# A change to a kernel

A Trainium2 kernel in raw Bass. Each change is traced through the code before it is run; then its result is given, and at the end why.

## The inputs

From the reference program:

~~~python
kernel_name = 'mk_seq_preln_d2_jaxref_r8_29e18d'
~~~

The reference program's inputs, by name, type and shape:

~~~text
L0_attn_x: float32 [8, 512, 128]
L0_attn_Wd_q_w: float32 [128, 64]
L0_attn_Wd_q_b: float32 [64]
L0_attn_Wu_q_w: float32 [64, 128]
L0_attn_Wu_q_b: float32 [128]
L0_attn_Wq_r_w: float32 [64, 128]
L0_attn_Wq_r_b: float32 [128]
L0_attn_Wk_r_w: float32 [128, 128]
L0_attn_Wk_r_b: float32 [128]
L0_attn_Wd_kv_w: float32 [128, 64]
L0_attn_Wd_kv_b: float32 [64]
L0_attn_Wu_k_w: float32 [64, 128]
L0_attn_Wu_k_b: float32 [128]
L0_attn_Wu_v_w: float32 [64, 128]
L0_attn_Wu_v_b: float32 [128]
L0_attn_Wo_w: float32 [128, 128]
L0_attn_Wo_b: float32 [128]
L0_ffn_gate_w: float32 [8, 128]
L0_ffn_gate_bias: float32 [8]
L0_ffn_w1: float32 [8, 128, 128]
L0_ffn_w3: float32 [8, 128, 128]
L0_ffn_w2: float32 [8, 128, 128]
L0_ffn_sw1: float32 [256, 128]
L0_ffn_sw3: float32 [256, 128]
L0_ffn_sw2: float32 [128, 256]
L1_attn_w_qkv: float32 [192, 128]
L1_attn_w_proj: float32 [128, 128]
L1_attn_q_gain: float32 [16]
L1_ffn_gate_w: float32 [6, 128]
L1_ffn_gate_b: float32 [6]
L1_ffn_ew1: float32 [6, 128, 128]
L1_ffn_ew2: float32 [6, 128, 128]
L1_ffn_ew3: float32 [6, 128, 128]
L1_ffn_fc1: float32 [128, 128]
L1_ffn_fc2: float32 [128, 128]
L1_ffn_fc3: float32 [128, 128]
~~~

## The kernel

This version passes the check below. Parts that the changes do not touch are left out, as marked.

~~~python
from contextlib import ExitStack
import numpy as np
import concourse.bass as bass
from concourse import mybir
F32 = mybir.dt.float32
F16 = mybir.dt.float16
BF16 = mybir.dt.bfloat16
I32 = mybir.dt.int32
ALU = mybir.AluOpType
ACT = mybir.ActivationFunctionType
AX = mybir.AxisListType.X
RMAX = bass.bass_isa.ReduceOp.max
P = 128
BATCH, SEQ = 8, 512
NT = SEQ // P
HEADS, HD = 16, 8
GROUPS = 4
GH = HEADS // GROUPS
KV1 = 4
VW = 32
VH = HD + 1
EXPERTS = (8, 6)
SHARED = (2, 1)
TOTAL = tuple(e + s for e, s in zip(EXPERTS, SHARED))
SCORE_SCALE = (1.0 / float(np.sqrt(np.float32(HEADS + 64 + 64))), 1.0 / float(np.sqrt(np.float32(HD))))
SAFE = 60.0
WS = 256.0
GS = 16384.0
LN_EPS = 1e-5
RMS_EPS = float(np.finfo(np.float32).eps)
MAGIC = float(0x5F3759DF)
FAR = -1e30
# ... lines 33 to 38 stand in the diff
         14: "a_value", 16: "a_rope_q", 18: "a_query", 19: "a_split_q", 23: "a_norms", 27: "a_heads",
         30: "a_flag", 31: "a_shift"},
        {3: "a_stats", 5: "a_norm", 7: "a_turn", 9: "a_qkv", 11: "a_square", 13: "a_rms", 15: "a_rope", 17: "a_gain",
         18: "a_transpose a_split_k a_split_q", 23: "a_norms", 27: "a_heads", 30: "a_flag", 31: "a_shift"}),
    gather=(
# ... lines 44 to 46 left out
        {2: "f_out01", 4: "f_out23", 6: "f_turn f_rms", 8: "f_project", 9: "f_stats", 11: "f_norm", 13: "f_split",
         15: "f_logits f_scores", 19: "f_choose0", 20: "f_choose1", 22: "f_choose2", 24: "f_gT",
         26: "f_gate0", 28: "f_gate1", 30: "f_gate2"}),
    experts=(dict.fromkeys((1, 4, 7, 10, 13, 16, 19, 22, 25, 28), "x"),
             dict.fromkeys((1, 5, 9, 13, 17, 21, 25), "x")))
# ... lines 52 to 58 stand in the diff
    ctx = ExitStack()
    with ctx:
        def sb(name, shape, dt=F32):
            return ctx.enter_context(nc.sbuf_tensor(name, shape, dt))
        ident = sb("ident", [P, P])
        ident16 = sb("ident16", [P, P], F16)
        blockones = sb("blockones", [P, P], BF16)
        headmask = sb("headmask", [P, 2 * GH])
        causal = sb("causal", [P, P])
        place = sb("place", [P, 2, 4 * 8])
        cosT = sb("cosT", [P, SEQ])
        sinT = sb("sinT", [P, SEQ])
        cos1 = sb("cos1", [P, NT, HD])
        sin1 = sb("sin1", [P, NT, HD])
        w_ct = sb("w_ct", [P, P])
        w_q = sb("w_q", [P, 3, P])
        w_k = sb("w_k", [P, 2, P])
        w_ckv = sb("w_ckv", [P, 2, P])
        w_o = sb("w_o", [P, P])
        bcol = sb("bcol", [P, 8])
        bv_row = sb("bv_row", [P, P])
        bo_row = sb("bo_row", [P, P])
        gb_row = sb("gb_row", [P, 2, 8])
        gain_row = sb("gain_row", [P, P])
        tern = sb("tern", [P, 5 * 64])
        up_hi = sb("up_hi", [P, sum(TOTAL) * 2 * P], F16)
        up_lo = sb("up_lo", [P, sum(TOTAL) * 2 * P], F16)
        down = sb("down", [P, sum(TOTAL) * P])
        gw_hi = sb("gw_hi", [P, 2 * 8], F16)
        gw_lo = sb("gw_lo", [P, 2 * 8], F16)
        gsel = sb("gsel", [P, 8, P], F16)
# ... lines 90 to 108 left out
        k_head = sb("k_head", [P, GH, 6 * SEQ], F16)
        vals = [sb(f"vals{n}", [P, NT, HEADS * VH + VW]) for n in range(2)]
        prob = sb("prob", [P, 3, GH, SEQ])
        o_sb = sb("o_sb", [P, GROUPS, SEQ])
# ... lines 113 to 119 left out
        smax = sb("smax", [P, SEQ])
        norms = sb("norms", [P, 4])
# ... lines 122 to 128 left out
        f_s = sb("f_s", [P, 4, 8])
        f_xn = sb("f_xn", [P, NT, P])
        f_hi = [sb(f"f_hi{l}", [P, SEQ], F16) for l in range(2)]
        f_lo = [sb(f"f_lo{l}", [P, SEQ], F16) for l in range(2)]
# ... lines 133 to 146 stand in the diff
                         hi_made=(2, 2), squares_made=(2, 2), lo_made=(2, 0), keys_placed=(192, 192),
                         queries_placed=(192, 192), shift_cleared=(1, 1), heads_masked=(1, 1), bound_made=(1, 1),
                         bound_spread=(1, 1), flag_made=(1, 1), maxima_full=(65, 65), maxima_read=(65, 65)),
            gather=dict(mix_normed=(1, 1), mix_hi_made=(1, 1), router_exp=(1, 1), gates_made=(1, 1)),
            experts=dict(tanh_made=TOTAL, hidden_gated=EXPERTS, down_added=TOTAL),
            end=dict(sum_copied=(1, 1), x_stored=(16, 16)))
        STAGE_OF = {name: stage for stage, names in COUNTS.items() for name in names}
# ... lines 154 to 237 stand in the diff
            nc.gpsimd.sem_clear(range(all_sems[0], all_sems[-1] + 1))
# ... lines 239 to 245 stand in the diff
        def tile(buf, i):
            return buf[:, i * P:(i + 1) * P]
        def pieces(slot):
# ... lines 249 to 255 stand in the diff
                            experts += name == "x"
                halves.append(now)
            assert slot["experts"] is None or experts == TOTAL[slot["experts"]]
            return halves
        def run(numbers, later):
            slots = [slot_of(n) for n in numbers]
            plan = [pieces(slot) for slot in slots]
            order = [(i, p) for i, halves in enumerate(plan) for half in halves for p in half]
            def part(i, stage):
                return (numbers[i] - LAG[stage]) % 2
            def rows(i, stage, of):
                n = (numbers[i] - LAG[stage]) % BATCH + later
                return of[bass.ds(n, 1)].rearrange("a (t p) d -> p (a t) d", p=P)
            def at(name, i, k=1):
                stage = STAGE_OF[name]
                per = COUNTS[stage][name]
                assert 1 <= k <= per[slots[i][stage]], (name, i, k)
                return sum(per[s[stage]] for s in slots[:i] if s[stage] is not None) + k
            def use(bank, i, name, k=0):
                n = 0
                for j, (what, kk) in order:
                    n += bank in USES.get(what, "")
                    if (j, what, kk) == (i, name, k):
                        return n
                raise AssertionError((bank, i, name, k))
            with nc.Block() as block:
                @block.sync
                def _(sp):
                    for i, s in enumerate(slots):
                        layer = s["prepare"]
                        if layer is not None:
                            places = PLACES[part(i, "prepare")]
                            if i:
                                sp.wait_ge(sems["att_normed"], at("att_normed", i - 1))
# ... lines 290 to 295 stand in the diff
                        if layer is not None:
                            sp.wait_ge(sems["hi_made"], at("hi_made", i, 1))
                            for p0 in (0, 32):
                                for g in range(GROUPS):
                                    sp.dma_start(k_st[p0:p0 + 32, g, :], khi[32 * g:32 * g + 32, :])\
                                        .then_inc(sems["keys_placed"], 16)
                            if layer:
                                sp.wait_ge(a_read, use("A", i, "a_transpose"))
                            else:
                                sp.wait_ge(sems["lo_made"], at("lo_made", i, 1))
                            for g in range(GROUPS):
                                sp.dma_start(k_st[64:96, g, :], klo[32 * g:32 * g + 32, :])\
                                    .then_inc(sems["keys_placed"], 16)
                            sp.wait_ge(sems["hi_made"], at("hi_made", i, 2))
                            if s["rounds"] is not None:
                                sp.wait_ge(sems["scores_full"], at("scores_full", i, 4 * NT))
                            for p0 in (0, 64):
                                for g in range(GROUPS):
                                    sp.dma_start(q_st[p0:p0 + 32, places[g], :], qhi[32 * g:32 * g + 32, :])\
                                        .then_inc(sems["queries_placed"], 16)
                            if layer:
                                sp.wait_ge(b_read, use("B", i, "a_transpose"))
                            else:
                                sp.wait_ge(sems["lo_made"], at("lo_made", i, 2))
                            for g in range(GROUPS):
                                sp.dma_start(q_st[32:64, places[g], :], qlo[32 * g:32 * g + 32, :])\
                                    .then_inc(sems["queries_placed"], 16)
                    ends = [i for i, s in enumerate(slots) if s["end"] is not None]
                    if ends:
                        sp.wait_ge(sems["x_stored"], at("x_stored", ends[-1], 16))
                @block.gpsimd
                def _(pool):
# ... lines 328 to 334 left out
                    def keep_residual(i, layer):
# ... lines 336 to 339 left out
                        if layer == 0:
                            nc.gpsimd.tensor_tensor(keep[:], x_in[:], bo_row[:, None, :].to_broadcast([P, NT, P]),
                                                    ALU.add).then_inc(sems["resid_kept"], 1)
                        else:
                            nc.gpsimd.tensor_copy(keep[:], x_in[:]).then_inc(sems["resid_kept"], 1)
                    def clear_shift(i, layer):
# ... lines 346 to 355 left out
                        own = PLACES[part(i, "prepare")][2]
                        nc.gpsimd.memset(q_st[96:128, own:own + 2, :], 0.0).then_inc(sems["shift_cleared"], 1)
                        pool.wait_ge(sems["shift_cleared"], at("shift_cleared", i))
                    def spread_bound(i):
                        pool.wait_ge(sems["bound_made"], at("bound_made", i))
                        nc.gpsimd.partition_all_reduce(norms[:, 3:4], norms[:, 2:3], P, RMAX).then_inc(sems["bound_spread"], 1)
                    def gate_expert(i, layer, k):
                        e = k - SHARED[layer]
                        if e < 0:
                            return
                        pool.wait_ge(b_read, use("B", i, "x", k))
                        if k >= 2:
                            pool.wait_ge(sems["down_added"], at("down_added", i, k - 1))
# ... lines 369 to 374 stand in the diff
                            if s["rounds"] == 1:
                                mask(i, half // 2, half % 2)
                                masked[0] = half + 1
                            for name, k in plan[i][half]:
                                if name == "a_query" or name == "a_gain":
                                    clear_shift(i, s["prepare"])
                                elif name == ("a_latent" if s["prepare"] == 0 else "a_qkv"):
                                    keep_residual(i, s["prepare"])
                                elif name == "a_norms":
                                    spread_bound(i)
                                elif name == "x":
                                    gate_expert(i, s["experts"], k)
                @block.scalar
                def _(act):
# ... lines 389 to 398 left out
                    def turn_norm(i):
                        act.wait_ge(b_full, use("B", i, "a_turn"))
                        A(xnT[:], ps[:, BB, :], ACT.Copy).then_inc(b_read, 1)
                    def latent(i):
                        act.wait_ge(a_full, use("A", i, "a_latent"))
                        A(ctT[:], ps[:, AB, :], ACT.Identity, bias=bcol[:, 0:1]).then_inc(a_read, 1)
# ... lines 405 to 412 left out
                    def split(i, layer, n):
# ... lines 414 to 418 left out
                        else:
                            act.wait_ge((a_full, b_full)[n], use("AB"[n], i, "a_transpose"))
# ... lines 421 to 424 left out
                    def turn_out(i):
                        act.wait_ge(a_full, use("A", i, "f_turn"))
                        A(yT[:], ps[:, AB, :], ACT.Copy).then_inc(a_read, 1)
                    def mix_hi(i, layer):
                        act.wait_ge(a_full, use("A", i, "f_split"))
                        A(f_hi[part(i, "gather")][:], ps[:, AB, :], ACT.Copy).then_inc(sems["mix_hi_made"], 1)
# ... lines 431 to 435 left out
                    def turn_gates(i):
                        act.wait_ge(a_full, use("A", i, "f_gT"))
                        A(gT[:], ps[:, AB, :], ACT.Copy).then_inc(a_read, 1)
                    def spread_gates(i, layer, name):
                        for half, (bank, full, read) in enumerate(((AB, a_full, a_read), (BB, b_full, b_read))):
                            act.wait_ge(full, use("AB"[half], i, name))
                            e = 2 * int(name[-1]) + half
                            other = slots[i]["experts"]
                            if other is not None and e < EXPERTS[other]:
                                act.wait_ge(sems["hidden_gated"], at("hidden_gated", i, e + 1))
                            A(gate[:, e, :], ps[:, bank, :], ACT.Copy, scale=1.0 / GS)\
                                .then_inc(read, 1)
                    def expert(i, layer, k):
                        act.wait_ge(a_full, use("A", i, "x", k))
                        if k >= 2:
                            act.wait_ge(a_read, use("A", i, "x", k - 2))
                        A(th[:, k % 2, :], ps[:, AB, :], ACT.Tanh, scale=0.5 / WS).then_inc(sems["tanh_made"], 1)
                    def copy_sum(i):
# ... lines 454 to 459 stand in the diff
                                exponentials(i, s["rounds"], j // 2, j % 2)
                            for name, k in plan[i][j]:
                                if name == "a_turn":
                                    turn_norm(i)
# ... lines 464 to 467 left out
                                elif name in ("a_split_k", "a_split_q"):
                                    split(i, s["prepare"], 0 if name == "a_split_k" else 1)
                                elif name == "f_turn":
                                    turn_out(i)
                                elif name == "f_split":
                                    mix_hi(i, s["gather"])
                                elif name == "f_scores":
                                    router_exp(i, s["gather"])
# ... lines 476 to 484 left out
                def _(dve):
                    done = [0]
                    def step(ins):
                        done[0] += 1
                        ins.then_inc(sems["dve_step"], 1)
                    def settle():
                        dve.wait_ge(sems["dve_step"], done[0])
                    def link(ins):
                        step(ins)
                        settle()
# ... lines 495 to 511 left out
                    def norm_apply(src, dst, mv, s, name):
                        rsqrt(s[:, 0, 0:NT], s[:, 1, 0:NT], s[:, 2, 0:NT])
                        link(V.scalar_tensor_tensor(s[:, 3, 0:NT], mv[:, :, 0], -1.0, s[:, 1, 0:NT], ALU.mult, ALU.mult))
                        for b in range(NT):
                            last = V.tensor_scalar(dst[:, b, :], src[:, b, :], s[:, 1, b:b + 1], s[:, 3, b:b + 1],
                                                   ALU.mult, ALU.add)
                        last.then_inc(sems[name], 1)
                    def rope_parts(i, name, cols):
                        dve.wait_ge(a_full, use("A", i, name))
                        V.scalar_tensor_tensor(ropeA[:, 0:SEQ], ps[:, AB, :], bcol[:, cols[0]:cols[0] + 1], cosT[:],
                                               ALU.add, ALU.mult).then_inc(a_read, 1)
                        dve.wait_ge(b_full, use("B", i, name))
                        V.scalar_tensor_tensor(ropeB[:, 0:SEQ], ps[:, BB, :], bcol[:, cols[1]:cols[1] + 1], sinT[:],
                                               ALU.add, ALU.mult).then_inc(b_read, 1)
                        dve.wait_ge(b_read, use("B", i, name))
                    def rope_sum(i, name, col, dst, made):
                        dve.wait_ge(a_full, use("A", i, name))
                        V.scalar_tensor_tensor(ropeA[:, 0:SEQ], ps[:, AB, :], bcol[:, col:col + 1], ropeA[:, 0:SEQ],
                                               ALU.add, ALU.add).then_inc(a_read, 1)
                        dve.wait_ge(a_read, use("A", i, name))
                        V.tensor_tensor(dst[:], ropeA[:, 0:SEQ], ropeB[:, 0:SEQ], ALU.add).then_inc(sems[made], 1)
                        dve.wait_ge(sems[made], at(made, i))
                    def values0(i):
                        dve.wait_ge(b_full, use("B", i, "a_value"))
                        to = vals[part(i, "prepare")][:, :, 0:HEADS * VH].rearrange("p t (h d) -> p t h d", d=VH)
                        V.tensor_tensor(to[:, :, :, 0:HD], ps[:, BB, :].rearrange("p (t h d) -> p t h d", t=NT, d=HD),
                                        bv_row[:].rearrange("p (h d) -> p h d", d=HD)[:, None, :, :]
                                        .to_broadcast([P, NT, HEADS, HD]), ALU.add).then_inc(b_read, 1)
# ... lines 540 to 586 left out
                    def head_keys(i, layer):
# ... lines 588 to 590 left out
                        for g in (0, 2):
                            to = PLACES[part(i, "prepare")][g] * SEQ
                            for hh in range(GH):
                                last = V.tensor_scalar(k_head[:, hh, to:to + 2 * SEQ],
# ... lines 595 to 602 left out
                    def shift(i, layer):
# ... lines 604 to 606 left out
                        with dve.If(small == 0):
# ... lines 608 to 628 left out
                            for g in range(GROUPS):
                                last = V.tensor_copy(q_st[96:128, PLACES[part(i, "prepare")][g], :], ps[32 * g:32 * g + 32, AB, :])
# ... lines 631 to 633 left out
                            dve.sem_inc(sems["dve_step"], done[0] - before)
# ... lines 635 to 639 left out
                    def scale_out(i, b):
# ... lines 641 to 644 left out
                        V.tensor_tensor(y_tok[:, b, :].rearrange("p (h d) -> p h d", d=HD), o[:, :, 0:HD],
                                        rden[:, b, :][:, :, None].to_broadcast([P, HEADS, HD]), ALU.mult).then_inc(read, 1)
# ... lines 647 to 653 left out
                    def add_out(i, layer):
                        x_a, x_m = x_att[part(i, "gather")], x_mix[part(i, "gather")]
                        dve.wait_ge(b_full, use("B", i, "f_project"))
                        if layer == 0:
                            V.tensor_tensor(x_m[:].rearrange("p t d -> p (t d)"), ps[:, BB, :],
                                            x_a[:].rearrange("p t d -> p (t d)"), ALU.add).then_inc(b_read, 1)
                        else:
                            for b in range(NT):
                                last = V.scalar_tensor_tensor(x_m[:, b, :], ps[:, BB, b * P:(b + 1) * P],
                                                              o_s[:, 1, b:b + 1], x_a[:, b, :], ALU.mult, ALU.add)
                            last.then_inc(b_read, 1)
                        dve.wait_ge(b_read, use("B", i, "f_project"))
                    def mix_lo(i, layer):
                        dve.wait_ge(sems["mix_hi_made"], at("mix_hi_made", i))
                        n = part(i, "gather")
                        V.tensor_tensor(f_lo[n][:], ps[:, AB, :], f_hi[n][:], ALU.subtract).then_inc(a_read, 1)
                    def router_logits(i, layer):
# ... lines 671 to 675 left out
                        if layer == 0:
                            link(V.tensor_reduce(f_s[:, 0, 0:NT], lg, AX, ALU.max))
                            V.tensor_tensor(v3(0), lg, f_s[:, 0, 0:NT][:, :, None].to_broadcast([P, NT, E]),
                                            ALU.subtract).then_inc(b_read, 1)
                        else:
                            V.scalar_tensor_tensor(v3(0), lg, 1.0 / WS, gb_row[:, 1, None, 0:E].to_broadcast([P, NT, E]),
                                                   ALU.mult, ALU.add).then_inc(b_read, 1)
                    def choose(i, layer, part_):
# ... lines 684 to 712 left out
                        if layer == 1:
                            link(V.tensor_reduce(col(0), v3(2), AX, ALU.add))
                            link(V.tensor_scalar(col(0), col(0), 1e-8, None, ALU.add))
                            link(V.reciprocal(col(1), col(0)))
                            link(V.tensor_tensor(v3(2), v3(2), wide(col(1)), ALU.mult))
                        link(V.tensor_scalar(g_tok[:, :, 0:E], v3(2), GS, None, ALU.mult))
                        V.scalar_tensor_tensor(g_tok[:, :, 8:8 + E], v3(2), GS, g_tok[:, :, 0:E],
                                               ALU.mult, ALU.subtract).then_inc(sems["gates_made"], 1)
                    def expert(i, layer, k):
# ... lines 722 to 724 left out
                        V.scalar_tensor_tensor(u[:, k % 2, :], th[:, k % 2, :], 1.0, ps[:, AB, :],
                                               ALU.add, ALU.mult).then_inc(a_read, 1)
                        dve.wait_ge(b_full, use("B", i, "x", k))
                        dve.wait_ge(a_read, use("A", i, "x", k))
                        if k >= 2:
                            if k - 2 < SHARED[layer]:
                                dve.wait_ge(sems["down_added"], at("down_added", i, k - 1))
                            else:
# ... lines 733 to 738 stand in the diff
                        dve.wait_ge(a_full, use("A", i, "e_add"))
                        V.tensor_tensor(x_out[:].rearrange("p t d -> p (t d)"), ps[:, AB, :],
                                        x_mix[part(i, "end")][:].rearrange("p t d -> p (t d)"), ALU.add).then_inc(a_read, 1)
                        dve.wait_ge(a_read, use("A", i, "e_add"))
                    for i, s in enumerate(slots):
                        for half in range(2 * ROUNDS):
                            if s["rounds"] is not None and half > 1 and half % (2 * NT) == 1:
                                copy_heads(i, s["rounds"], half // (2 * NT) - 1)
                            for name, k in plan[i][half]:
                                if name == "a_stats":
                                    dve.wait_ge(sems["x_loaded"], at("x_loaded", i, 16))
# ... lines 750 to 755 stand in the diff
                                    rope_sum(i, name, 1, kf, "key_made")
                                elif name == "a_value":
                                    values0(i)
                                elif name == "a_rope_q":
                                    rope_parts(i, name, (5, 6))
# ... lines 761 to 770 left out
                                elif name in ("a_split_k", "a_split_q"):
                                    low_part(i, s["prepare"], 0 if name == "a_split_k" else 1)
# ... lines 773 to 804 left out
                def _(pe):
                    mm = nc.tensor.matmul
                    def scores(i, layer, j):
# ... lines 808 to 811 left out
                        for half in range(2):
# ... lines 813 to 816 left out
                            for hh in (2 * half, 2 * half + 1):
                                last = mm(ps[:, hh, q0:SEQ], k_head[:, hh, keys:keys + P], q_st[:, place_, q0:SEQ],
                                          start=True, stop=True)
                            last.then_inc(sems["scores_full"], 1)
                    def values(i, layer, j):
# ... lines 822 to 829 left out
                        for hh in range(GH):
                            head = VH * (g if layer else g * GH + hh)
                            vh = vals[part(i, "rounds")][:, kb, head:head + VW]
                            last = mm(ps[32 * hh:32 * hh + 32, OB, q0:SEQ], vh, prob[:, j % 3, hh, q0:SEQ],
                                      start=kb == 0, stop=kb == NT - 1)
                        last.then_inc(sems["values_added"], 1)
                    def free(i, name, k=0):
                        if "A" in USES[name]:
                            if use("A", i, name, k) > 1:
                                pe.wait_ge(a_read, use("A", i, name, k) - 1)
                        if "B" in USES[name]:
                            if use("B", i, name, k) > 1:
                                pe.wait_ge(b_read, use("B", i, name, k) - 1)
                    def turn(bank, src, full):
                        for b in range(NT):
                            last = nc.tensor.transpose(ps[:, bank, b * P:(b + 1) * P], src[:, b, :], ident[:])
                        last.then_inc(full, 1)
                    def norms_up(i):
                        free(i, "a_norms")
                        pe.wait_ge(sems["squares_made"], at("squares_made", i, 1))
                        mm(ps[:, AB, :], blockones[:], ksq[:], start=True, stop=True).then_inc(a_full, 1)
                        pe.wait_ge(sems["squares_made"], at("squares_made", i, 2))
                        mm(ps[:, BB, :], blockones[:], qsq[:], start=True, stop=True).then_inc(b_full, 1)
                    def qkv(i):
                        pe.wait_ge(b_read, use("B", i, "a_turn"))
                        free(i, "a_qkv")
                        for b in range(NT):
                            c = 192 * (b % 2)
                            last = mm(ps[:, AB + b // 2, c:c + 192], tile(xnT, b), tern[:, 0:192], start=True, stop=True)
                            if b % 2:
                                last.then_inc((a_full, b_full)[b // 2], 1)
                    def shift(i, layer):
# ... lines 862 to 866 left out
                        pe.wait_ge(a_read, sum("A" in USES.get(w[0], "") for _, w in before))
                        pe.wait_ge(b_read, sum("B" in USES.get(w[0], "") for _, w in before))
                        small = pe.value_load(flag[0:1, 0:1], min_val=0, max_val=1)
                        with pe.If(small == 0):
# ... lines 871 to 884 left out
                            for b in range(NT):
                                last = mm(ps[:, AB, b * P:(b + 1) * P], negm[:, b, :], ident16[:], start=True, stop=True)
                            last.then_inc(sems["maxima_full"], 1)
# ... lines 888 to 890 left out
                    def out_turn(i, layer, name):
# ... lines 892 to 894 left out
                        for b in ((0, 1) if name == "f_out01" else (2, 3)):
                            for g in range(GROUPS):
                                last = nc.tensor.transpose(ps[:, AB + b % 2, g * P:(g + 1) * P],
                                                           o_sb[:, g, b * P:(b + 1) * P], ident[:])
                            last.then_inc((a_full, b_full)[b % 2], 1)
                    def logits(i, layer):
                        E, n = EXPERTS[layer], part(i, "gather")
                        pe.wait_ge(a_read, use("A", i, "f_split"))
                        free(i, "f_logits")
                        for b in range(NT):
# ... lines 905 to 908 left out
                            last = mm(o, tile(f_hi[n], b), lo, start=False, stop=True)
                        last.then_inc(b_full, 1)
                    def spread_gates(i, name):
                        pe.wait_ge(a_read, use("A", i, "f_gT"))
                        free(i, name)
                        e = 2 * int(name[-1])
                        mm(ps[:, AB, :], gsel[:, e, :], gT[:], start=True, stop=True).then_inc(a_full, 1)
                        mm(ps[:, BB, :], gsel[:, e + 1, :], gT[:], start=True, stop=True).then_inc(b_full, 1)
                    def up(i, layer, k):
                        for bank, b, full, read, c in ((AB, 0, a_full, a_read, "A"), (BB, 1, b_full, b_read, "B")):
                            if use(c, i, "x", k) > 1:
                                pe.wait_ge(read, use(c, i, "x", k) - 1)
                            hi, lo = up_w(up_hi, layer, k, b), up_w(up_lo, layer, k, b)
                            n = part(i, "experts")
# ... lines 923 to 925 left out
                    def down_to(i, layer, k):
                        if k == 0 and slots[i]["end"] is not None:
# ... lines 928 to 930 left out
                            src = v[:, k % 2, :]
                        else:
                            pe.wait_ge(sems["hidden_gated"], at("hidden_gated", i, k + 1 - SHARED[layer]))
                            src = h[:, k % 2, :]
# ... lines 935 to 940 stand in the diff
                                if half % 2 == 0:
                                    scores(i, s["rounds"], half // 2)
# ... lines 943 to 949 stand in the diff
                                elif name == "a_latent":
                                    pe.wait_ge(b_read, use("B", i, "a_turn"))
                                    free(i, name)
                                    mm(ps[:, AB, :], w_ct[:], xnT[:], start=True, stop=True).then_inc(a_full, 1)
                                elif name == "a_rope_k":
                                    free(i, name)
                                    mm(ps[:, AB, :], w_k[:, 0, :], xnT[:], start=True, stop=True).then_inc(a_full, 1)
                                    mm(ps[:, BB, :], w_k[:, 1, :], xnT[:], start=True, stop=True).then_inc(b_full, 1)
                                elif name == "a_key":
                                    free(i, name)
                                    mm(ps[:, AB, :], w_ckv[:, 0, :], ctT[:], start=True, stop=True).then_inc(a_full, 1)
                                elif name == "a_value":
                                    free(i, name)
                                    for b in range(NT):
                                        last = mm(ps[:, BB, b * P:(b + 1) * P], tile(ctT, b), w_ckv[:, 1, :],
                                                  start=True, stop=True)
                                    last.then_inc(b_full, 1)
                                elif name == "a_rope_q":
                                    free(i, name)
                                    mm(ps[:, AB, :], w_q[:, 1, :], ctT[:], start=True, stop=True).then_inc(a_full, 1)
                                    mm(ps[:, BB, :], w_q[:, 2, :], ctT[:], start=True, stop=True).then_inc(b_full, 1)
                                elif name == "a_query":
                                    free(i, name)
                                    mm(ps[:, AB, :], w_q[:, 0, :], ctT[:], start=True, stop=True).then_inc(a_full, 1)
# ... lines 974 to 986 left out
                                elif name == "f_turn":
                                    pe.wait_ge(a_read, use("A", i, "f_out23"))
# ... lines 989 to 991 left out
                                elif name == "f_project":
                                    pe.wait_ge(a_read, use("A", i, "f_turn"))
                                    free(i, name)
                                    for b in range(NT):
                                        last = mm(ps[:, BB, b * P:(b + 1) * P], tile(yT, b),
                                                  tern[:, 192:320] if s["gather"] else w_o[:], start=True, stop=True)
                                    last.then_inc(b_full, 1)
# ... lines 999 to 1004 left out
                                elif name == "f_gT":
                                    pe.wait_ge(sems["gates_made"], at("gates_made", i))
                                    free(i, name)
                                    for b in range(NT):
                                        last = mm(ps[:, AB, b * P:(b + 1) * P], g_tok[:, b, :], ident16[:],
                                                  start=True, stop=True)
                                    last.then_inc(a_full, 1)
# ... lines 1012 to 1033 left out
def lay_out(i):
# ... lines 1035 to 1040 left out
    A, F, G, H = "L0_attn_", "L0_ffn_", "L1_attn_", "L1_ffn_"
# ... lines 1042 to 1073 left out
    gw = np.zeros((P, 16), np.float32)
# ... lines 1075 to 1086 left out
    place = np.zeros((2, 32), np.float32)
    for layer, e in enumerate(EXPERTS):
        place[layer, 0:NT * e] = np.tile(np.arange(e, 0, -1), NT)
# ... lines 1090 to 1104 left out
    o["cos1"], o["sin1"] = tiles(cat([c, c], 1)), tiles(cat([sn, -sn], 1))
# ... lines 1106 to 1117 left out
~~~

## The check

Each version is built for the chip and then run in the instruction-level simulator with its race detector on. The run must end, and the outputs must be finite and agree with the reference within bounds. A version can fail by a data race, a semaphore race, a deadlock, NaN or inf, wrong values, a read of memory that it has not written, or a refusal by the build. The simulator fills memory that was never written with NaN and refuses most reads of bytes that still belong to an earlier tile. The race detector takes semaphore waits and drains, with what follows from them, as order. Queue order serves between TensorE's matmuls and transposes, except in the row-tile case below; on another engine it does not order a compute instruction's write after an earlier compute instruction's read, whatever the distance. It also counts as data races, when nothing orders them, two engines on one PSUM bank and 32-partition quadrant, reads included; two matmuls from different row tiles of one tiling mode into one bank and quadrant; and two Pool instructions in which different Q7 cores both read or both write the same 16 partitions, the cores being counted from each operand's start partition. A wait on an engine's compute instruction covers its earlier compute instructions. Most reads of SBUF or PSUM bytes last written under another tensor's name are refused, padding included.

## Change 1, to the kernel above

~~~diff
--- before.py
+++ after.py
@@ -33,6 +33,7 @@
 ROUNDS = GROUPS * NT
 LAG = dict(prepare=0, rounds=1, gather=2, experts=3, end=4)
 PLAN = dict(
+    weights=({12: "w_split", 20: "w_ternary", 24: "w_turn"},),
     end=({0: "e_copy", 2: "e_add"},) * 2,
     prepare=(
         {3: "a_stats", 5: "a_norm", 7: "a_turn", 9: "a_latent", 10: "a_rope_k", 12: "a_key", 13: "a_split_k",
@@ -52,7 +53,7 @@
 USES = dict(f_out01="AB", f_out23="AB", f_turn="A", f_project="B", f_split="A", f_logits="B", f_gT="A",
             f_gate0="AB", f_gate1="AB", f_gate2="AB", f_gate3="AB", e_add="A", x="AB", a_turn="B", a_latent="A",
             a_rope_k="AB", a_key="A", a_value="B", a_rope_q="AB", a_query="A", a_norms="AB", a_qkv="AB",
-            a_transpose="AB")
+            a_transpose="AB", w_turn="A")
 OB, AB, BB, YB = 4, 5, 6, 7
 PLACES = ((0, 1, 2, 3), (0, 1, 4, 5))
 def build(nc, t, out):
@@ -133,14 +134,19 @@
         r = sb("r", [P, 8, 32])
         g_tok = sb("g_tok", [P, NT, P], F16)
         gT = sb("gT", [P, SEQ], F16)
-        gate = sb("gate", [P, 8, SEQ])
-        th = sb("th", [P, 2, SEQ])
-        u = sb("u", [P, 2, SEQ])
-        v = sb("v", [P, 2, SEQ])
-        h = sb("h", [P, 2, SEQ])
+        work = sb("work", [P, 16, SEQ])
+        gate, th, u, v, h = work[:, 0:8, :], work[:, 8:10, :], work[:, 10:12, :], work[:, 12:14, :], work[:, 14:16, :]
         ps = ctx.enter_context(nc.psum_tensor("ps", [P, 8, 512], F32))
-        stage = prob[:, :, :, :].rearrange("p a b c -> p (a b c)")
+        NUP = sum(TOTAL) * 2 * P
+        raw = work[:].rearrange("p a b -> p (a b)")
+        up_raw, gw_raw = raw[:, 0:NUP], raw[:, 8 * SEQ + 4 * P:8 * SEQ + 4 * P + 16]
+        tern_raw = raw[0:64, 9 * SEQ:9 * SEQ + 5 * P].rearrange("p (s n) -> p s n", n=P)
+        tern_out = raw[0:64, 11 * SEQ:11 * SEQ + 5 * P]
+        tb, td, tq = (raw[0:64, k * SEQ:(k + 1) * SEQ].bitcast(BF16)[:, 0:5 * P] for k in (13, 14, 15))
+        tsc = raw[0:64, 10 * SEQ + 2 * P:10 * SEQ + 3 * P].bitcast(BF16)[:, 0:10]
+        tsum, lim, neg = (raw[0:64, 12 * SEQ + k * P:12 * SEQ + k * P + 10] for k in (1, 2, 3))
         COUNTS = dict(
+            weights=dict(weights_split=(1,), ternary_made=(1,)),
             rounds=dict(scores_full=(32, 32), probs_made=(32, 32), probs_masked=(0, 32), values_added=(16, 16),
                         heads_copied=(4, 4)),
             prepare=dict(x_loaded=(16, 16), att_normed=(1, 1), resid_kept=(1, 1), key_made=(1, 0), query_made=(1, 0), qk_made=(0, 1),
@@ -154,84 +160,21 @@
         sems = {n: ctx.enter_context(nc.semaphore(n)) for n in
                 list(STAGE_OF) + ["A_full", "A_read", "B_full", "B_read", "dve_step", "pool_step"]}
         loaded = ctx.enter_context(nc.semaphore("loaded"))
-        setup = ctx.enter_context(nc.semaphore("setup"))
+        weights_loaded = ctx.enter_context(nc.semaphore("weights_loaded"))
         a_full, a_read, b_full, b_read = (sems[n] for n in ("A_full", "A_read", "B_full", "B_read"))
-        consts = [(ident, "ident"), (ident16, "ident16"), (headmask, "headmask"),
-                  (causal, "causal"), (place, "place"), (cosT, "cosT"), (sinT, "sinT"), (cos1, "cos1"), (sin1, "sin1"),
-                  (w_ct, "w_ct"), (w_q, "w_q"), (w_k, "w_k"), (w_ckv, "w_ckv"), (w_o, "w_o"), (bcol, "bcol"),
-                  (bv_row, "bv_row"), (bo_row, "bo_row"), (gb_row, "gb_row"), (gain_row, "gain_row"),
-                  (down, "down"), (gsel, "gsel")]
-        NUP = sum(TOTAL) * 2 * P
-        wq5 = o_sb[0:64, 0:2, :].rearrange("p a b -> p (a b)")[:, 0:640].rearrange("p (s n) -> p s n", n=P)
-        t5 = o_sb[0:64, 2:4, :].rearrange("p a b -> p (a b)")[:, 0:640].rearrange("p (s n) -> p s n", n=P)
-        tb = k_head[0:64, 0, 0:640].bitcast(BF16)
-        td = k_head[0:64, 1, 0:640].bitcast(BF16)
-        tq = k_head[0:64, 2, 0:640].bitcast(BF16)
-        tsc = k_head[0:64, 3, 0:10].bitcast(BF16)
-        tsum = norms[0:64, :]
+        consts = [(ident, "ident"), (w_ct, "w_ct"), (bcol, "bcol"), (w_k, "w_k"), (w_ckv, "w_ckv"), (w_q, "w_q"),
+                  (cosT, "cosT"), (sinT, "sinT"), (bv_row, "bv_row"), (bo_row, "bo_row"), (smax[:, 0:P], "blocks"),
+                  (headmask, "headmask"), (causal, "causal"), (ident16, "ident16"), (w_o, "w_o")]
+        weights = [(up_raw, "w_up"), (gw_raw, "gw"), (tern_raw, "w_tern"), (down, "down"), (gsel, "gsel"),
+                   (gb_row, "gb_row"), (place, "place"), (gain_row, "gain_row"), (cos1, "cos1"), (sin1, "sin1")]
         with nc.Block() as block:
-            @block.sync
-            def _(sp):
-                for tile, name in consts:
-                    sp.dma_start(tile[:], t[name]).then_inc(loaded, 16)
-                sp.dma_start(smax[:, 0:P], t["blocks"]).then_inc(loaded, 16)
-                sp.dma_start(wq5, t["w_tern"]).then_inc(loaded, 16)
-                sp.dma_start(stage[:, 0:NUP], t["w_up"]).then_inc(loaded, 16)
-                sp.dma_start(stage[:, 5000:5000 + 16], t["gw"]).then_inc(loaded, 16)
             @block.gpsimd
             def _(pool):
-                nc.gpsimd.memset(vals[0][:], 1.0).then_inc(sems["pool_step"], 1)
-                nc.gpsimd.memset(vals[1][:], 1.0).then_inc(sems["pool_step"], 1)
+                nc.gpsimd.memset(vals[0][:], 1.0)
+                nc.gpsimd.memset(vals[1][:], 1.0)
                 nc.gpsimd.memset(g_tok[:], 0.0).then_inc(sems["pool_step"], 1)
-                pool.wait_ge(sems["pool_step"], 3)
+                pool.wait_ge(sems["pool_step"], 1)
                 nc.gpsimd.memset(k_st[96:128, :, :], 0.0)
-            @block.vector
-            def _(dve):
-                n = [0]
-                def link(ins):
-                    n[0] += 1
-                    ins.then_inc(sems["dve_step"], 1)
-                    dve.wait_ge(sems["dve_step"], n[0])
-                dve.wait_ge(loaded, 16 * (len(consts) + 4))
-                nc.vector.tensor_copy(blockones[:], smax[:, 0:P])
-                link(nc.vector.tensor_scalar(up_hi[:], stage[:, 0:NUP], WS, None, ALU.mult))
-                nc.vector.scalar_tensor_tensor(up_lo[:], stage[:, 0:NUP], WS, up_hi[:],
-                                               ALU.mult, ALU.subtract).then_inc(setup, 1)
-                link(nc.vector.tensor_scalar(gw_hi[:], stage[:, 5000:5016], WS, None, ALU.mult))
-                nc.vector.scalar_tensor_tensor(gw_lo[:], stage[:, 5000:5016], WS, gw_hi[:],
-                                               ALU.mult, ALU.subtract).then_inc(setup, 1)
-                tb3 = tb.rearrange("p (s n) -> p s n", n=P)
-                link(nc.vector.tensor_copy(tb3, wq5))
-                for g in range(10):
-                    link(nc.vector.tensor_reduce(t5[:, 0, g:g + 1], tb[:, g * 64:(g + 1) * 64], AX, ALU.add,
-                                                 apply_absolute_value=True))
-                link(nc.vector.tensor_scalar(tsc, t5[:, 0, 0:10], 1.0 / 64, None, ALU.mult))
-                link(nc.vector.tensor_scalar(tsc, tsc, 1e-8, None, ALU.max))
-                lim = t5[:, 1, 0:10]
-                link(nc.vector.tensor_scalar(lim, tsc, 0.5 + 2.0 ** -9, None, ALU.mult))
-                neg = t5[:, 1, 10:20]
-                link(nc.vector.tensor_scalar(neg, lim, -1.0, None, ALU.mult))
-                for g in range(10):
-                    c = slice(g * 64, (g + 1) * 64)
-                    link(nc.vector.tensor_scalar(tq[:, c], tb[:, c], lim[:, g:g + 1], None, ALU.is_gt))
-                    link(nc.vector.tensor_scalar(td[:, c], tb[:, c], neg[:, g:g + 1], None, ALU.is_lt))
-                link(nc.vector.tensor_tensor(tq, tq, td, ALU.subtract))
-                for g in range(10):
-                    c = slice(g * 64, (g + 1) * 64)
-                    link(nc.vector.tensor_scalar(tq[:, c], tq[:, c], tsc[:, g:g + 1], None, ALU.mult))
-                link(nc.vector.tensor_tensor(td, tq, tb, ALU.subtract))
-                link(nc.vector.tensor_tensor(tq, tb, td, ALU.add))
-                t5f = t5.rearrange("p s n -> p (s n)")
-                nc.vector.tensor_copy(t5f, tq).then_inc(setup, 1)
-                dve.wait_ge(setup, 4)
-                nc.vector.tensor_copy(tern[:], ps[:, 0, 0:320])
-            @block.tensor
-            def _(pe):
-                pe.wait_ge(loaded, 16 * (len(consts) + 4))
-                pe.wait_ge(setup, 3)
-                for s in range(5):
-                    last = nc.tensor.transpose(ps[:, 0, s * 64:(s + 1) * 64], t5[:, s, :], ident[0:64, 0:64])
-                last.then_inc(setup, 1)
         all_sems = sorted(s.num for s in sems.values())
         assert all_sems == list(range(all_sems[0], all_sems[-1] + 1))
         def clear_all():
@@ -239,7 +182,8 @@
             nc.all_engine_barrier()
         clear_all()
         def slot_of(n):
-            return {stage: (n - lag) // BATCH if 0 <= n - lag < 2 * BATCH else None for stage, lag in LAG.items()}
+            slot = {stage: (n - lag) // BATCH if 0 <= n - lag < 2 * BATCH else None for stage, lag in LAG.items()}
+            return {**slot, "weights": 0 if n == 1 else None}
         def up_w(w, layer, k, b):
             i = ((TOTAL[0] if layer else 0) + k) * 2 + b
             return w[:, i * P:(i + 1) * P]
@@ -249,7 +193,7 @@
             halves, experts = [], 0
             for half in range(2 * ROUNDS):
                 now = []
-                for stage in ("end", "prepare", "gather", "experts"):
+                for stage in ("weights", "end", "prepare", "gather", "experts"):
                     if slot[stage] is not None:
                         for name in PLAN[stage][slot[stage]].get(half, "").split():
                             now.append((name, experts if name == "x" else 0))
@@ -290,6 +234,11 @@
                                 sp.wait_ge(sems["resid_kept"], at("resid_kept", i - 1))
                             sp.dma_start(x_in[:], rows(i, "prepare", out if layer else t["x"]))\
                                 .then_inc(sems["x_loaded"], 16)
+                        if numbers[i] == 0:
+                            for tile_, name in consts:
+                                sp.dma_start(tile_[:], t[name]).then_inc(loaded, 16)
+                            for tile_, name in weights:
+                                sp.dma_start(tile_[:], t[name]).then_inc(weights_loaded, 16)
                         if s["end"] is not None:
                             sp.wait_ge(a_read, use("A", i, "e_add"))
                             sp.dma_start(rows(i, "end", out), x_out[:]).then_inc(sems["x_stored"], 16)
@@ -369,6 +318,8 @@
                         nc.gpsimd.tensor_tensor(h[:, k % 2, :], v[:, k % 2, :], gate[:, e, :], ALU.mult)\
                             .then_inc(sems["hidden_gated"], 1)
                         done_experts[0] = e + 1
+                    if numbers[0] == 0:
+                        pool.wait_ge(loaded, 16 * len(consts))
                     for i, s in enumerate(slots):
                         done_experts, masked = [0], [0]
                         for half in range(2 * ROUNDS):
@@ -454,6 +405,8 @@
                         if i:
                             act.wait_ge(sems["down_added"], at("down_added", i - 1, TOTAL[slots[i - 1]["experts"]]))
                         A(yT[:], ps[:, YB, :], ACT.Copy).then_inc(sems["sum_copied"], 1)
+                    if numbers[0] == 0:
+                        act.wait_ge(loaded, 16 * len(consts))
                     for i, s in enumerate(slots):
                         for j in range(2 * ROUNDS):
                             if s["rounds"] is not None:
@@ -733,6 +686,36 @@
                                 dve.wait_ge(sems["hidden_gated"], at("hidden_gated", i, k - 1 - SHARED[layer]))
                         V.scalar_tensor_tensor(v[:, k % 2, :], u[:, k % 2, :], 0.5 / (WS * WS), ps[:, BB, :],
                                                ALU.mult, ALU.mult).then_inc(b_read, 1)
+                    def split_weights():
+                        dve.wait_ge(weights_loaded, 16 * len(weights))
+                        link(V.tensor_scalar(up_hi[:], up_raw, WS, None, ALU.mult))
+                        V.scalar_tensor_tensor(up_lo[:], up_raw, WS, up_hi[:], ALU.mult, ALU.subtract)
+                        link(V.tensor_scalar(gw_hi[:], gw_raw, WS, None, ALU.mult))
+                        V.scalar_tensor_tensor(gw_lo[:], gw_raw, WS, gw_hi[:],
+                                               ALU.mult, ALU.subtract).then_inc(sems["weights_split"], 1)
+                    def ternary_weights():
+                        link(V.tensor_copy(tb.rearrange("p (s n) -> p s n", n=P), tern_raw))
+                        for g in range(10):
+                            step(V.tensor_reduce(tsum[:, g:g + 1], tb[:, g * 64:(g + 1) * 64], AX, ALU.add,
+                                                 apply_absolute_value=True))
+                        settle()
+                        link(V.tensor_scalar(tsc, tsum, 1.0 / 64, None, ALU.mult))
+                        link(V.tensor_scalar(tsc, tsc, 1e-8, None, ALU.max))
+                        link(V.tensor_scalar(lim, tsc, 0.5 + 2.0 ** -9, None, ALU.mult))
+                        link(V.tensor_scalar(neg, lim, -1.0, None, ALU.mult))
+                        for g in range(10):
+                            c = slice(g * 64, (g + 1) * 64)
+                            step(V.tensor_scalar(tq[:, c], tb[:, c], lim[:, g:g + 1], None, ALU.is_gt))
+                            step(V.tensor_scalar(td[:, c], tb[:, c], neg[:, g:g + 1], None, ALU.is_lt))
+                        settle()
+                        link(V.tensor_tensor(tq, tq, td, ALU.subtract))
+                        for g in range(10):
+                            c = slice(g * 64, (g + 1) * 64)
+                            step(V.tensor_scalar(tq[:, c], tq[:, c], tsc[:, g:g + 1], None, ALU.mult))
+                        settle()
+                        link(V.tensor_tensor(td, tq, tb, ALU.subtract))
+                        link(V.tensor_tensor(tq, tb, td, ALU.add))
+                        V.tensor_copy(tern_out, tq).then_inc(sems["ternary_made"], 1)
                     def add_sum(i):
                         if i and slots[i - 1]["end"] is not None:
                             dve.wait_ge(sems["x_stored"], at("x_stored", i - 1, 16))
@@ -750,6 +733,16 @@
                                     norm_stats(x_in, a_st, a_mv, a_s)
                                 elif name == "a_norm":
                                     norm_apply(x_in, a_xn, a_mv, a_s, "att_normed")
+                                    if numbers[i] == 0:
+                                        dve.wait_ge(loaded, 16 * len(consts))
+                                        link(V.tensor_copy(blockones[:], smax[:, 0:P]))
+                                elif name == "w_split":
+                                    split_weights()
+                                elif name == "w_ternary":
+                                    ternary_weights()
+                                elif name == "w_turn":
+                                    dve.wait_ge(a_full, use("A", i, "w_turn"))
+                                    V.tensor_copy(tern[:], ps[:, AB, 0:5 * 64]).then_inc(a_read, 1)
                                 elif name == "a_rope_k":
                                     rope_parts(i, name, (2, 3))
                                 elif name == "a_key":
@@ -935,6 +928,8 @@
                         n = (TOTAL[0] if layer else 0) + k
                         mm(ps[:, YB, :], down[:, n * P:(n + 1) * P], src, start=k == 0, stop=k == TOTAL[layer] - 1)\
                             .then_inc(sems["down_added"], 1)
+                    if numbers[0] == 0:
+                        pe.wait_ge(loaded, 16 * len(consts))
                     for i, s in enumerate(slots):
                         for half in range(2 * ROUNDS):
                             if s["rounds"] is not None:
@@ -943,7 +938,14 @@
                                 elif half > 1:
                                     values(i, s["rounds"], half // 2 - 1)
                             for name, k in plan[i][half]:
-                                if name == "a_turn":
+                                if name == "w_turn":
+                                    pe.wait_ge(sems["ternary_made"], at("ternary_made", i))
+                                    free(i, name)
+                                    for k in range(5):
+                                        last = nc.tensor.transpose(ps[:, AB, k * 64:(k + 1) * 64],
+                                                                   tern_out[:, k * P:(k + 1) * P], ident[0:64, 0:64])
+                                    last.then_inc(a_full, 1)
+                                elif name == "a_turn":
                                     pe.wait_ge(sems["att_normed"], at("att_normed", i))
                                     free(i, name)
                                     turn(BB, a_xn, b_full)
~~~

### Trace

1. Hunks in order.
- PLAN gains `weights`: `w_split` at half 12, `w_ternary` at 20, `w_turn` at 24.
- USES gains `w_turn="A"` (bank AB = 5).
- `gate, th, u, v, h` become views of one tensor `work` [128, 16, 512] fp32; staging views are cut from `raw`; COUNTS gains `weights_split`, `ternary_made`.
- `setup` is replaced by `weights_loaded`; the setup DMAs and the DVE and PE setup blocks go; two Pool memsets lose their increments, and the wait becomes `pool_step >= 1`.
- `slot_of`: `weights` is 0 for n == 1 only.
- `pieces` walks `weights` first.
- SP issues 15 `consts` and 10 `weights` DMAs in slot 0, after the `x_in` load.
- Pool, ACT and PE wait on `loaded >= 240` before their slot loops.
- DVE gains `split_weights`, `ternary_weights`, the `blockones` copy and the `tern` copy.
- PE gains five transposes into AB.

2. Layout of `raw`, 8192 fp32 columns. TOTAL = (10, 7), NUP = 17 * 256 = 4352.
- `up_raw` 0:4352; `gw_raw` 4608:4624 (128 partitions); `tern_raw` 4608:5248 (partitions 0:64).
- `tsc` 5376:5504; `tern_out` 5632:6272; `tsum` 6272:6282; `lim` 6400:6410; `neg` 6528:6538.
- `tb` from 6656, `td` from 7168, `tq` from 7680, each 640 bf16 = 320 columns.

The starts of two views: `8 * SEQ + 4 * P` = 4096 + 512 = 4608, and `9 * SEQ` = 4608. They coincide. `gw_raw` and `tern_raw[:, 0, 0:16]` are the same bytes on partitions 0 to 63. The old code kept them apart: `stage[:, 5000:5016]` in `prob`, `wq5` in `o_sb`. All other pairs are disjoint: 4352 < 4608, 5248 < 5376, 5504 < 5632, and `tern_out` ends exactly where `tsum` begins.

3. Are the two writers of those bytes ordered? The loop is `for tile_, name in weights: sp.dma_start(tile_[:], t[name]).then_inc(weights_loaded, 16)`. Trip 0 writes `up_raw`, trip 1 writes `gw_raw`, trip 2 writes `tern_raw`, trip 9 writes `sin1`. No `sp.wait_ge` stands inside the loop or between trips 1 and 2. The Trainium skill, "DMA: Bandwidth & Descriptors", states that two DMAs on the same queue are not ordered: a later descriptor may complete before an earlier one has finished writing, and only a wait on the completion semaphore orders them. The only wait on `weights_loaded` is DVE's, for 160, after both. Two DMA writes to work[0:64, 4608:4624] therefore have nothing between them: a write-after-write data race, present on every schedule, in slot 0.

4. What follows if the run continues past that point? `split_weights` reads `gw_raw` after the wait for 160. Partitions 0:64 then hold either `gw` or `w_tern` data. Either the router weights `gw_hi`, `gw_lo` are wrong on half the rows, or 16 columns of the ternary source are. That yields wrong values, visible only at the end and so later than step 3.

5. Does the build refuse anything first? The five old tensors sum to 8 + 2 + 2 + 2 + 2 = 16 planes, equal to `work`, so SBUF use does not grow. The bitcast views now go fp32 to bf16: 512 fp32 give 1024 bf16, cut to 640; 128 fp32 give 256 bf16, cut to 10; starts are 4-byte aligned. DVE operands of `ternary_weights` all start at partition 0, and `lim`, `neg` are fp32 pointer scalars. The transposes take [64, 128] fp32 from SBUF into ps[:, 5, k*64:(k+1)*64], k = 0 to 4, columns 0:320 of one bank. `use` reads `USES.get(what, "")`, so `w_split` and `w_ternary` need no entry; `free` is called for `w_turn` alone, which has one. `at("ternary_made", i)` reads `per[0]` = 1 and sums over slots with `weights` not None. The semaphores `loaded` and `weights_loaded` are allocated after `sems`, so the contiguity assert is untouched. No refusal appears in the printed lines.

6. Setup block. Removed waits: `loaded`, `setup` 3 and 4, the `dve_step` links. Pool now runs three memsets on distinct tensors, one increment, one wait for 1, which covers the earlier two. The wait is ahead of the `k_st` memset; `clear_all()` follows with `all_engine_barrier`. The three memsets run with no wait between them, but on different tensors, all starting at partition 0, so each core keeps its own 16 partitions. The `k_st[96:128]` memset, which starts elsewhere, is behind the wait. This closes.

7. Waits on `loaded`. 15 DMAs of 16 give 240, and each waiter asks for the full 240, so only complete arrival meets it. The semaphore is outside the cleared range. Can it deadlock? In slot 0, i = 0, SP has no wait before these DMAs: the `att_normed` wait is under `if i`. DVE waits after `a_norm` at half 5. Its earlier work in slot 0 is `a_stats` and `a_norm` on `x_in`, and the body of `norm_stats` is left out. `bcol` and `cosT` are first read at half 10, `blockones` by PE at half 23, behind `squares_made`, whose producer lines are left out. SP's `at("hi_made", ...)` waits come after the DMA issue and do not block it.

8. `smax[:, 0:P]` is read by the linked `blockones` copy; later writers of `smax` lie in the left-out `shift` lines, at half 31 at the earliest, after `link` has settled.

9. `ternary_weights` chain. It has no wait of its own on `weights_loaded`; the wait at half 12 of the same slot precedes it on DVE. `tb` is linked; ten reduces write separate `tsum` columns, then `settle`; twenty compares write disjoint slices, then `settle`; `tq - td` is linked; ten scalings, `settle`; `td` is rewritten after its read has been waited on. `tsum`, `lim`, `neg`, `tsc` are each written before they are read. The unlinked `up_lo` write is covered by the following `link`; the `gw_lo` write by the first link at half 20.

10. `w_turn` on bank A, slot 1, half 24. Before it is `a_norms` (half 23), after it the shift at half 31. PE waits for `ternary_made` and `a_read >= use - 1`, writes, increments `a_full`; DVE waits for `a_full >= use`, copies, increments `a_read`. One full and one read per use keeps the counts paired, and the `shift` sums use `USES.get`, which includes it.

11. Reuse of `work`. `gate` is first written in slot 2 by ACT, behind `a_full` of a use later than `w_turn`, which follows DVE's `a_read` on the `tern` copy and so all DVE weight work. `th`, `u`, `v`, `h` start in slot 3 by the same chain; PE's reads of `tern_out` complete before its `a_full` increment. Weights such as `down` and `gsel` reach other engines through that `a_read` as well. How `run` is split into blocks is left out.

12. Weighing. The overlap at column 4608 comes from printed constants, and the two DMAs are adjacent with no wait, so the race is certain and is met at the first slot. Wrong router or ternary weights rank second, since they show only in the outputs. The forecast is a data race between the `gw` and `w_tern` loads.

Verdict before the run: it fails with a data race (chance of passing: 3 in 100).

### Result

The version failed with a data race.

~~~text
RaceCondition: Single-core race (core 0)
WRITE(work) without proper synchronization with prior op WRITE(work) that updates weights_loaded to 32, but this WRITE only waited on weights_loaded >= 0. Both are SDMA packets (numbered per (queue, engine) ring, over the whole run, in the order their producers registered them): prior is packets on HWDGE queue of SP (qSPDynamicHW) engines 0,1,2,3,4,5,6,7,8,9,10,11,12,13,14,15 (#17 on engine 0); current is packets on HWDGE queue of SP (qSPDynamicHW) engines 0,1,2,3,4,5,6,7,8,9,10,11,12,13,14,15 (#18 on engine 0): the two DMAs spray these bytes over their engines differently (or the simulator do [cut]
Prior Instruction I-101 :  SP DMACopy out=[dt.float32@work_set+4608:[[8192, 128], [1, 16]]] in=[dt.float32@in_gw_set:[[16, 128], [1, 16]]] queue=qSPDynamicHW mode=Copy oob_is_err=True cce_op=AluOpType.bypass single_packet=False ant_dge_precooked=True  update:S[weights_loaded]+=16
Current Instruction I-102 :  SP DMACopy out=[dt.float32@work_set+4608:[[8192, 64], [1, 640]]] in=[dt.float32@in_w_tern_set:[[640, 64], [1, 640]]] queue=qSPDynamicHW mode=Copy oob_is_err=True cce_op=AluOpType.bypass single_packet=False ant_dge_precooked=False  update:S[weights_loaded]+=16
~~~

## Trying a fix

Step 3 found this fault: I-101 (`gw`, 16 columns, 128 partitions) and I-102 (`w_tern`, 640 columns, 64 partitions) both write `work` from 4608, unordered; the message is cut after the spray remark. `gw_raw` needs its own columns; 4352:4608 is free, and step 2's other views are disjoint.

~~~diff
--- before.py
+++ after.py
@@ -140,5 +140,5 @@
         NUP = sum(TOTAL) * 2 * P
         raw = work[:].rearrange("p a b -> p (a b)")
-        up_raw, gw_raw = raw[:, 0:NUP], raw[:, 8 * SEQ + 4 * P:8 * SEQ + 4 * P + 16]
+        up_raw, gw_raw = raw[:, 0:NUP], raw[:, 8 * SEQ + 3 * P:8 * SEQ + 3 * P + 16]
         tern_raw = raw[0:64, 9 * SEQ:9 * SEQ + 5 * P].rearrange("p (s n) -> p s n", n=P)
         tern_out = raw[0:64, 11 * SEQ:11 * SEQ + 5 * P]
~~~

`gw_raw` moves to 4480:4496, above `up_raw`, which ends at 4352, and below `tern_raw`, which starts at 4608. The two DMAs then share no byte and need no order, and `split_weights` reads clean router weights. No count and no space total changes. The remaining risk is a second fault that the stop at slot 0 hid, in the reuse of `work` or in left-out lines; the printed waits make that unlikely. Chance of passing: 83 in 100.

The patched version passed the check.

The pass confirms the cause: with `gw_raw` at 4480:4496 the two loads share no byte, and no second fault stood behind the race in the simulator; the patched version was not run on a chip. The patch cures the fault by giving each source its own columns. It adds no wait, keeps both loads free to overlap, and gives up no part of the change.

## Why change 1 failed

Two DMAs on SP's queue that write the same bytes need a wait on a completion semaphore between them; the Trainium skill, "DMA: Bandwidth & Descriptors", states that a shared queue does not order them. The earlier kernel needed no such wait here, because it staged these weights in two tensors, `prob` and `o_sb`.

A chip would be harmed too, by the code alone: those bytes hold one source only, and `split_weights` and `ternary_weights` each need their own. The wrong outputs are not run.

The trace in hindsight. The forecast of the trace was right, and by the real cause, which steps 2 and 3 reached. One statement of step 7 is false: `bcol` is first read at half 9, not half 10, by ACT in `latent` (`bias=bcol[:, 0:1]`, piece `a_latent`). That read is behind ACT's own wait on `loaded`, so the verdict does not change. The wrong values of step 4 come from the same overlap and are not run; the patched version does not have them, since the overlap is gone. The result settles step 5: the build accepted the kernel. Steps 7, 8 and 11 rested partly on left-out lines (`norm_stats`, the `squares_made` producers, `shift`, the split of `run`). The failing run could not confirm them; the pass of the patched version, which leaves those lines as they were, shows no fault there in the simulator.

To carry over. When staging buffers are cut as views from one shared tensor, turn every offset into a plain column number and compare the ranges per partition, because expressions such as `8 * SEQ + 4 * P` and `9 * SEQ` can be equal. DMAs issued back to back into overlapping views have no order, and a wait for the first load alone would still leave only one of the two contents in the shared bytes. Views may share bytes when the second write also waits for the last read of the first content.
